# A change to a kernel

A Trainium2 kernel in raw Bass. Each change is traced through the code before it is run; then its result is given, and at the end why.

## The inputs

From the reference program:

~~~python
kernel_name = 'mk_adj_resnorm_d2_adj_r2_b5f724'
~~~

The reference program's inputs, by name, type and shape:

~~~text
x: float32 [64, 128, 256]
adj: int32 [64, 128, 128]
L0_gnn_W_proj: float32 [256, 256]
L0_gnn_W_att: float32 [8, 64]
L0_gnn_b_att: float32 [8]
L1_gnn_attn_w: float32 [3, 512]
L1_gnn_attn_b: float32 [3]
L1_gnn_W1: float32 [3, 256, 1024]
L1_gnn_b1: float32 [3, 1024]
L1_gnn_W2: float32 [3, 1024, 256]
L1_gnn_b2: float32 [3, 256]
L1_gnn_g1: float32 [3, 256]
L1_gnn_beta1: float32 [3, 256]
L1_gnn_g2: float32 [3, 256]
L1_gnn_beta2: float32 [3, 256]
~~~

## The kernel

This version passes the check below. Parts that the changes do not touch are left out, as marked.

~~~python
from contextlib import ExitStack
from itertools import cycle
import concourse.bass as bass
from concourse import mybir
F32 = mybir.dt.float32
F32R = mybir.dt.float32r
BF16 = mybir.dt.bfloat16
I32 = mybir.dt.int32
ALU = mybir.AluOpType
ACT = mybir.ActivationFunctionType
AX_X = mybir.AxisListType.X
EPS = 1e-5
SLOPE = 0.2
MASKED = -(2.0 ** 100)
def graph_network(nc, x, adj, w_proj, w_att, b_att, attn_w, attn_b, W1, b1, W2, b2,
                  g1, beta1, g2, beta2, out):
    B, N, D = x.shape
    H, K2 = w_att.shape
    KH = K2 // 2
    L = attn_w.shape[0]
    F = W1.shape[2]
    P = N
    G = 4
    S = 2
    TURNS = B // (G * S)
    KD = D // P
    FT = F // P
    NG = G * N
    assert P == 128 and NG == 512 and H * KH == D and KD == 2
    SLOTS = S * L
    HF = FT // 2
    R = 2
    assert (SLOTS * FT) % R == 0
    SPAN = 3 * FT
    X_AT = [g for g in range(G)]
    SCORE_AT = [5 + 4 * (h // 2) + h % 2 for h in range(H)]
    EXP_AT = [8 + 4 * p for p in range(H // 2)]
    TURN_AT = [11 + 4 * (h // 2) + h % 2 for h in range(H - 2)] + [21, 22]
    TAKE_AT = [TURN_AT[2 * p + 1] + 2 for p in range(H // 2)]
    bank_uses = sorted([(at, "x", g) for g, at in enumerate(X_AT)] +
                       [(at, "score", h) for h, at in enumerate(SCORE_AT)] +
                       [(at, "probs", h) for h, at in enumerate(TURN_AT)])
    USES = len(bank_uses)
    use_index = {(kind, i): j for j, (_, kind, i) in enumerate(bank_uses)}
    SD_AT, SCORES_AT, PROBS_AT, SUM_AT = 2, 3, 5, 6
    KEEP_AT = 5
    END_AT = 4
    with ExitStack() as ctx:
        def sb(name, shape, dt=F32):
            return ctx.enter_context(nc.sbuf_tensor(name, shape, dt))
        def sem(name):
            return ctx.enter_context(nc.semaphore(name))
        w1_hi, w1_lo = (sb(f"w1_{p}", [P, L, KD, F], F32R) for p in ("hi", "lo"))
        w2_hi, w2_lo = (sb(f"w2_{p}", [P, L, FT, D], F32R) for p in ("hi", "lo"))
        PW = D + 2 * H
        wp_hi, wp_lo = (sb(f"wp_{p}", [P, KD, PW], F32R) for p in ("hi", "lo"))
# ... lines 57 to 61 left out
        NB, NK = L * FT, L * KD
# ... lines 63 to 71 left out
        MARKS = 16
# ... lines 73 to 75 left out
        xin = sb("xin", [P, S, G, D])
        x0 = sb("x0", [P, S, G, D])
        xs = sb("xs", [P, S, G, D])
        final = sb("final", [P, G, D])
        adj_in = sb("adj_in", [P, G, N], I32)
        edge0 = sb("edge0", [P, S, G, N], BF16)
# ... lines 82 to 88 left out
        hT_hi, hT_lo = (sb(f"hT_{p}", [P, NG], F32R) for p in ("hi", "lo"))
        w0 = sb("w0", [P, 4, NG])
        w1 = sb("w1", [P, NG])
        sd = sb("sd", [P, 2 * G])
        rows1 = sb("rows1", [32 + 2 * G, P], F32R)
        top0 = sb("top0", [P, 4, G])
        top1 = sb("top1", [P, G])
        row_max0, row_max1, neg_max0, neg_max1 = (sb(k, [P, G]) for k in
                                                  ("row_max0", "row_max1", "neg_max0", "neg_max1"))
        sums0 = sb("sums0", [P, 2, G, 2])
        sums1 = sb("sums1", [P, G])
        recip0 = sb("recip0", [P, G, 2])
        recip1 = sb("recip1", [P, G])
        NORMS = ("l0", "n1", "n2", "end")
        stats = {k: sb(f"stats_{k}", [P, G, 6]) for k in NORMS}
        meanvar = {k: sb(f"meanvar_{k}", [P, G, 2]) for k in NORMS}
        vareps = {k: sb(f"vareps_{k}", [P, G]) for k in NORMS}
        rstd = {k: sb(f"rstd_{k}", [P, G]) for k in NORMS}
        stage = [w0[:, 0:2, :], w0[:, 2:4, :]]
        watt_b = xs[:, 0, 0:2, :].rearrange("p a b -> p (a b)")[:, 0:H * K2].rearrange("p (h k) -> p h k", h=H)
        prod = xs[:, 1, 0, :]
        wp_in = x0[:, 0, 0:KD, :]
        wsum = x0[:, 1, 0:KD, 0:2 * H]
        rows_in = xs[0:NB + 2 * NK, 1, 1, 0:P]
        b2_b = xs[:, 0, 0:L, :]
        bank = [ctx.enter_context(nc.psum_tensor(f"bank{i}", [P, 512], F32)) for i in range(8)]
        U0, U1, V0, V1, Z, T, HB, HO = bank
# ... lines 116 to 118 left out
        HI_BY_ACT = 8
        def half(bank_, g):
            return bank_[:, (g % 2) * D:(g % 2) * D + D]
# ... lines 122 to 150 left out
        s_recip0 = sem("pair_recip")
# ... lines 152 to 164 left out
        s_pT_hi = sem("probsT_hi")
        s_pT_lo = sem("probsT_lo")
# ... lines 167 to 180 left out
        s_aff_step = sem("x_scaled")
        s_aff = sem("x_ready")
        s_sum = {k: sem(f"{k}_sum") for k in NORMS}
        s_stat = {k: sem(f"{k}_stats") for k in NORMS}
        s_var = {k: sem(f"{k}_meanvar") for k in NORMS}
        s_eps = {k: sem(f"{k}_vareps") for k in NORMS}
        s_rstd = {k: sem(f"{k}_rstd") for k in NORMS}
        s_norm = {k: sem(f"{k}_norm") for k in NORMS}
        s_out = sem("out_stored")
        PER = {"l0": S, "n1": SLOTS, "n2": SLOTS, "end": S}
        block = ctx.enter_context(nc.Block())
        def f32(ap):
            return ap.bitcast(F32)
        def spread(ap, shape):
            return ap.broadcast_to(shape)
        def wait_after_start(engine, semaphore, value):
            if not (isinstance(value, int) and value <= 0):
                engine.wait_ge(semaphore, value)
        def vector_waits(dve, semaphore, value):
            dve.wait_ge(semaphore, value)
            dve.memset(dve_mark[:, next(dve_marks)], 0.0)
        def pool_waits(pool, semaphore, value):
            pool.wait_ge(semaphore, value)
            pool.tensor_tensor(pool_mark[:, next(pool_marks)], half_neg[:, 0:1], half_neg[:, 0:1], ALU.mult)
        def all_partitions(ap, n):
            return ap.rearrange("(o n) -> o n", o=1).broadcast_to([P, n])
        def weight_blocks():
            for l in range(L):
                for part in range(KD):
                    yield True, l, part
                for part in range(2):
                    yield False, l, part
        blocks = list(weight_blocks())
        def stage_flat(b):
            return stage[b % 2].rearrange("p a n -> p (a n)")
        def weight_dst(b, t1, t2):
            up, l, part = blocks[b]
            if up:
                return t1[:, l, part, :]
            return t2[:, l, part * HF:(part + 1) * HF, :].rearrange("p f d -> p (f d)")
        @block.sync
        def _(sp):
# ... lines 223 to 234 left out
            def load_x(it, d, s):
                g0 = it * (S * G) + (d * S + s) * G
                sp.dma_start(xin[:, s, :, :], x[bass.ds(g0, G), :, :].rearrange("g p d -> p g d"))\
                  .then_inc(s_x[s], 16)
            def load_adj(it, d, s):
                g0 = it * (S * G) + (d * S + s) * G
                sp.dma_start(adj_in[:, :, :], adj[bass.ds(g0, G), :, :].rearrange("g p d -> p g d"))\
                  .then_inc(s_adj, 16)
            def store(it, d, s):
                g0 = it * (S * G) + (d * S + s) * G
                sp.wait_ge(s_norm["end"], it * (S * G) + (d * S + s + 1) * G)
                sp.dma_start(out[bass.ds(g0, G), :, :].rearrange("g p d -> p g d"), final[:, :, :])\
                  .then_inc(s_out, 16)
            def load_next(it, d, s):
                if s == 0:
# ... lines 250 to 267 left out
            for d in (TURNS - 2, TURNS - 1):
                for s in range(S):
                    store(0, d, s)
            sp.wait_ge(s_out, 16 * S * TURNS)
        @block.gpsimd
        def _(pool):
# ... lines 274 to 293 left out
            def edges(t, s):
                wait_after_start(pool, s_h_w, t * (S * H) - (S - 1 - s) * H)
                pool_waits(pool, s_adj, t * (16 * S) + 16 * (s + 1))
                pool.tensor_scalar(edge0[:, s, :, :], adj_in[:, :, :], 0.0, MASKED, ALU.is_le, ALU.mult)\
                    .then_inc(s_edge0, 1)
            def self_edges(t, s):
                pool.wait_ge(s_edge0, t * S + s + 1)
                wait_after_start(pool, s_w, t * SLOTS - (S - 1 - s))
                pool.tensor_tensor(edge1[:, s, :, :], edge0[:, s, :, :],
                                   spread(off_diag[:, :].rearrange("p (o n) -> p o n", o=1), [P, G, N]),
                                   ALU.mult).then_inc(s_edge1, 1)
            def inverse_root(t, kind, n):
                pool.wait_ge(s_eps[kind], t * PER[kind] + n + 1)
                pool.tensor_tensor(rstd[kind][:, :], vareps[kind][:, :], half_neg[:, :], ALU.pow)\
                    .then_inc(s_rstd[kind], 1)
            def residual(t, n, g):
                l, s = n // S, n % S
                pool.wait_ge(s_nT, t * (SLOTS * KD) + (n + 1) * KD)
                pool.tensor_tensor(xs[:, s, g, :], xs[:, s, g, :], gamma1[:, l, :], ALU.mult)\
                    .then_inc(s_res_step, 1)
                pool.wait_ge(s_res_step, t * (SLOTS * G) + n * G + g + 1)
                pool.tensor_tensor(xs[:, s, g, :], xs[:, s, g, :], shift1[:, l, :], ALU.add).then_inc(s_res, 1)
            def affine(t, n, g):
                l, s = n // S, n % S
                if n + S < SLOTS:
                    pool.wait_ge(s_sd, t * (SLOTS * G) + (n + S) * G + g + 1)
                else:
                    pool.wait_ge(s_norm["n2"], t * (SLOTS * G) + n * G + g + 1)
                pool.tensor_tensor(xs[:, s, g, :], xs[:, s, g, :], gamma2[:, l, :], ALU.mult)\
                    .then_inc(s_aff_step, 1)
                pool.wait_ge(s_aff_step, t * (SLOTS * G) + n * G + g + 1)
                pool.tensor_tensor(xs[:, s, g, :], xs[:, s, g, :], shift2[:, l, :], ALU.add)\
                    .then_inc(s_aff, 1)
            def slot(t, n, ff=True, before=True, after=True):
                pt, pn = (t, n - 1) if n else (t - 1, SLOTS - 1)
                if ff:
                    residual(t, n, 0)
                    if before:
                        inverse_root(pt, "n2", pn)
                    if n == 0:
                        inverse_root(t, "l0", 1)
                    if n == 3 and after:
                        inverse_root(t + 1, "l0", 0)
                    for g in range(1, G):
                        residual(t, n, g)
                    if before:
                        for g in range(G):
                            affine(pt, pn, g)
                        if pn >= SLOTS - S:
                            inverse_root(pt, "end", pn - (SLOTS - S))
                elif n == 3:
                    inverse_root(t + 1, "l0", 0)
                if after and n % 3 == 0:
                    edges(t + 1, n // 3)
                if after and n in (4, 5):
                    self_edges(t + 1, n - 4)
                if (ff and n + 1 < SLOTS) or (n + 1 == SLOTS and after):
                    mt, m = (t, n + 1) if n + 1 < SLOTS else (t + 1, 0)
                    inverse_root(mt, "n1", m)
            for n in range(SLOTS):
                slot(-1, n, ff=False, before=False)
            slot(0, 0, before=False)
            with pool.Fori(0, TURNS - 2) as it:
                for n in range(1, SLOTS):
                    slot(it, n)
                slot(it + 1, 0)
            for n in range(1, SLOTS):
                slot(TURNS - 2, n)
            for n in range(SLOTS):
                slot(TURNS - 1, n, after=False)
            inverse_root(TURNS - 1, "n2", SLOTS - 1)
            for g in range(G):
                affine(TURNS - 1, SLOTS - 1, g)
            inverse_root(TURNS - 1, "end", S - 1)
        @block.scalar
        def _(act):
# ... lines 370 to 380 left out
            for b, (up, l, part) in enumerate(blocks):
                act.wait_ge(s_stage[b % 2], 16 * (b // 2 + 1))
                if up:
                    act.wait_ge(s_cols, 1)
                    c = NB + l * KD + part
                    act.activation(weight_dst(b, w1_hi, w2_hi), stage_flat(b), ACT.Identity,
                                   scale=cols[:, c:c + 1]).then_inc(s_hi_done, 1)
                else:
                    act.activation(weight_dst(b, w1_hi, w2_hi), stage_flat(b), ACT.Copy)\
                       .then_inc(s_hi_done, 1)
            def xT_hi(t, s, g):
                act.wait_ge(s_hb, t * (S * USES) + s * USES + use_index["x", g] + 1)
                h = slice((g % 2) * KD * P, (g % 2 + 1) * KD * P)
                act.activation(hT_hi[:, h], HB[:, 0:KD * P], ACT.Copy).then_inc(s_xT_hi, 1)
            def xh_parts(t, s, g):
                act.wait_ge(s_proj, t * (S * G) + s * G + g + 1)
                act.activation(rows0[0:2 * H, g * P:(g + 1) * P], HO[0:2 * H, D:D + P], ACT.Identity,
                               bias=batt[:, :])
                act.activation(xh_hi[:, g, :], HO[:, 0:D], ACT.Copy).then_inc(s_xh_hi, 1)
            def head_exp(t, s, h):
                act.wait_ge(s_h_w, t * (S * H) + s * H + h + 1)
                for g in range(G):
                    c = slice(g * P, (g + 1) * P)
                    ins = act.activation(w0[:, h % 4, c], w0[:, h % 4, c], ACT.Exp, bias=top0[:, h % 4, g:g + 1],
                                         accum_out=sums0[:, h // 2 % 2, g, h % 2:h % 2 + 1])
                ins.then_inc(s_h_p, 1)
            def head_probsT_hi(t, s, h):
                act.wait_ge(s_hb, t * (S * USES) + s * USES + use_index["probs", h] + 1)
                act.activation(hT_hi[:, :], HB[:, :], ACT.Copy).then_inc(s_hT_hi, 1)
            def keep(t, s):
                act.wait_ge(s_xa_lo, t * SLOTS + s + 1)
                wait_after_start(act, s_sum["end"], t * (S * G) - (S - 1 - s) * G)
                act.activation(x0[:, s, :, :], xin[:, s, :, :], ACT.Copy).then_inc(s_kept, 1)
            def sdT_hi(t, m):
                act.wait_ge(s_sdT, t * SLOTS + m + 1)
                act.activation(rows1[0:2 * G, :], T[0:2 * G, 0:P], ACT.Copy).then_inc(s_sdT_hi, 1)
            def exponential(t, m):
                act.wait_ge(s_w, t * SLOTS + m + 1)
                for g in range(G):
                    c = slice(g * P, (g + 1) * P)
                    ins = act.activation(w1[:, c], w1[:, c], ACT.Exp, bias=top1[:, g:g + 1],
                                         accum_out=sums1[:, g:g + 1])
                ins.then_inc(s_p, 1)
            def probsT_hi(t, m):
                act.wait_ge(s_pT, t * SLOTS + m + 1)
                act.activation(nT_hi[:, 0, :], T[:, :], ACT.Copy).then_inc(s_pT_hi, 1)
            def nT_hi_parts(t, m):
                for k in range(KD):
                    act.wait_ge(s_nT, t * (SLOTS * KD) + m * KD + k + 1)
                    act.activation(nT_hi[:, k, :], [Z, T][k][:, :], ACT.Copy).then_inc(s_nT_hi, 1)
            def heads_step(t, s, step):
                for g in range(G):
                    if step == X_AT[g] + 1:
                        xT_hi(t, s, g)
                    if step == X_AT[g] + 2:
                        xh_parts(t, s, g)
                for h in range(H):
                    if step == TURN_AT[h] + 1:
                        head_probsT_hi(t, s, h)
                    if step == EXP_AT[h // 2]:
                        head_exp(t, s, h)
            def slot(t, n, ff=True, after=True):
                has_m = (ff and n + 1 < SLOTS) or (n + 1 == SLOTS and after)
                mt, m = (t, n + 1) if n + 1 < SLOTS else (t + 1, 0)
                for f in range(FT):
                    if ff:
                        e = n * FT + f
                        act.wait_ge(s_up, t * (SLOTS * FT) + e + 1)
                        b = bias1[:, (n // S) * FT + f:(n // S) * FT + f + 1]
                        wait_after_start(act, s_g_lo, t * (SLOTS * FT) + e - 1)
                        act.activation(g_full[:, f % 2, :], up_bank[f % 2][:, :], ACT.Gelu, bias=b)\
                           .then_inc(s_g, 1)
                        if f < HI_BY_ACT:
                            wait_after_start(act, s_down, t * (SLOTS * FT) + e - R + 1)
                            act.activation(G_hi[:, e % R, :], up_bank[f % 2][:, :], ACT.Gelu, bias=b)\
                               .then_inc(s_g_hi, 1)
                    if after:
                        heads_step(t + 1, n // 3, n % 3 * FT + f)
                    if has_m:
                        if f == SD_AT + 1:
                            sdT_hi(mt, m)
                        if f == PROBS_AT:
                            exponential(mt, m)
                        if f == PROBS_AT + 1:
                            probsT_hi(mt, m)
                    if f == KEEP_AT and n == 0 and ff:
                        keep(t, 1)
                    if f == KEEP_AT and n + 1 == SLOTS and after:
                        keep(t + 1, 0)
                if has_m:
                    nT_hi_parts(mt, m)
            for n in range(SLOTS):
                slot(-1, n, ff=False)
            slot(0, 0)
            with act.Fori(0, TURNS - 2) as it:
                for n in range(1, SLOTS):
                    slot(it, n)
                slot(it + 1, 0)
            for n in range(1, SLOTS):
                slot(TURNS - 2, n)
            for n in range(SLOTS):
                slot(TURNS - 1, n, after=False)
        @block.tensor
        def _(pe):
            def split_matmul(dst, a_hi, a_lo, b_hi, b_lo, first, last):
                pe.matmul(dst, a_hi, b_hi, start=first, stop=False)
                pe.matmul(dst, a_hi, b_lo, start=False, stop=False)
                return pe.matmul(dst, a_lo, b_hi, start=False, stop=last)
# ... lines 489 to 504 left out
            def heads_bank_free(t, s, use):
                wait_after_start(pe, s_hb_read, t * (S * USES) + s * USES + use_index[use])
# ... lines 507 to 527 left out
            def head_scores(t, s, h):
# ... lines 529 to 531 left out
                K = 32 + 2 * H
# ... lines 533 to 545 left out
            def head_sum(t, s, h):
                pe.wait_ge(s_hb_read, t * (S * USES) + s * USES + use_index["probs", h] + 1)
                pair = h // 2
                if pair and h % 2 == 0:
                    pe.wait_ge(s_taken, (t * S + s) * (H // 2) + pair)
                for g in range(G):
                    c = slice(g * P, (g + 1) * P)
# ... lines 553 to 556 left out
                mm.then_inc(s_head, 1)
            def heads_step(t, s, step):
                for g in range(G):
                    if step == X_AT[g] + 1:
                        project(t, s, g)
                for h in range(H):
                    if step == TURN_AT[h] + 1:
                        head_sum(t, s, h)
                for at, kind, i in bank_uses:
                    if step == at:
                        {"x": turn_x, "score": head_scores, "probs": turn_head}[kind](t, s, i)
            def turn_sd(t, m):
                pe.wait_ge(s_sd, t * (SLOTS * G) + (m + 1) * G)
                pe.transpose(T[0:2 * G, 0:P], sd[:, :], ident[:, :]).then_inc(s_sdT, 1)
            def scores(t, m):
                pe.wait_ge(s_sdT_lo, t * SLOTS + m + 1)
                K = 32 + 2 * G
                for g in range(G):
                    c = slice(g * P, (g + 1) * P)
                    pe.matmul(Z[:, c], spread(sel[0:K, G + g:G + g + 1], [K, P]), rows1[:, :], start=True, stop=False)
                    mm = pe.matmul(Z[:, c], rows1[:, :], spread(sel[0:K, g:g + 1], [K, P]), start=False, stop=True)
                mm.then_inc(s_z, 1)
            def turn_probs(t, m):
                pe.wait_ge(s_p, t * SLOTS + m + 1)
                for g in range(G):
                    c = slice(g * P, (g + 1) * P)
                    ins = pe.transpose(T[:, c], w1[:, c], ident[:, :])
                ins.then_inc(s_pT, 1)
            def aggregate(t, m, graphs):
                pe.wait_ge(s_xa_lo, t * SLOTS + m + 1)
                pe.wait_ge(s_pT_lo, t * SLOTS + m + 1)
                for g in graphs:
                    c = slice(g * P, (g + 1) * P)
                    split_matmul(half(agg_bank[g], g), nT_hi[:, 0, c], nT_lo[:, 0, c],
                                 xa_hi[:, g, :], xa_lo[:, g, :], True, True).then_inc(s_agg, 1)
            def turn_norm(t, m):
                for k in range(KD):
                    for g in range(G):
                        if k == 0:
                            pe.wait_ge(s_norm["n1"], t * (SLOTS * G) + m * G + g + 1)
                        ins = pe.transpose([Z, T][k][:, g * P:(g + 1) * P],
                                           xs[:, m % S, g, k * P:(k + 1) * P], ident[:, :])
                    ins.then_inc(s_nT, 1)
            def up(t, n, f):
                l = n // S
                e = n * FT + f
                c = slice(f * P, (f + 1) * P)
                if f == 0:
                    pe.wait_ge(s_nT_lo, t * (SLOTS * KD) + n * KD + 1)
                wait_after_start(pe, s_g_hi, t * (SLOTS * FT) + e - 1)
                for k in range(KD):
                    if f == 0 and k == KD - 1:
                        pe.wait_ge(s_nT_lo, t * (SLOTS * KD) + (n + 1) * KD)
                    mm = split_matmul(up_bank[f % 2][:, :], w1_hi[:, l, k, c], w1_lo[:, l, k, c],
                                      nT_hi[:, k, :], nT_lo[:, k, :], k == 0, k == KD - 1)
                mm.then_inc(s_up, 1)
            def down(t, n, f):
                l = n // S
                e = n * FT + f
                if f == 0:
                    wait_after_start(pe, s_sum["n2"], t * (SLOTS * G) + n * G)
                pe.wait_ge(s_g_lo, t * (SLOTS * FT) + e + 1)
                for g in range(G):
                    c = slice(g * P, (g + 1) * P)
                    mm = split_matmul(half(down_bank[g], g), G_hi[:, e % R, c], G_lo[:, e % R, c],
                                      w2_hi[:, l, f, :], w2_lo[:, l, f, :], f == 0 and g % 2 == 0, f == FT - 1 and g % 2 == 1)
                mm.then_inc(s_down, 1)
            def slot(t, n, ff=True, after=True):
                has_m = (ff and n + 1 < SLOTS) or (n + 1 == SLOTS and after)
                mt, m = (t, n + 1) if n + 1 < SLOTS else (t + 1, 0)
                if ff:
                    up(t, n, 0)
                    up(t, n, 1)
                for f in range(FT):
                    if ff:
                        if f + 2 < FT:
                            up(t, n, f + 2)
                        down(t, n, f)
                    if after:
                        heads_step(t + 1, n // 3, n % 3 * FT + f)
                    if has_m:
                        if f == SD_AT:
                            turn_sd(mt, m)
                        if f == SCORES_AT:
                            scores(mt, m)
                        if f == PROBS_AT:
                            turn_probs(mt, m)
                        if f == SUM_AT:
                            aggregate(mt, m, range(0, 2))
                        if f == SUM_AT + 1:
                            aggregate(mt, m, range(2, G))
                if has_m:
                    turn_norm(mt, m)
            for n in range(SLOTS):
                slot(-1, n, ff=False)
            slot(0, 0)
            with pe.Fori(0, TURNS - 2) as it:
                for n in range(1, SLOTS):
                    slot(it, n)
                slot(it + 1, 0)
            for n in range(1, SLOTS):
                slot(TURNS - 2, n)
            for n in range(SLOTS):
                slot(TURNS - 1, n, after=False)
        @block.vector
        def _(dve):
            steps = [0]
            def prep(ins):
                steps[0] += 1
                ins.then_inc(s_prep, 1)
                dve.wait_ge(s_prep, steps[0])
# ... lines 668 to 712 left out
            def low_part(dst, src, hi):
                return dve.tensor_tensor(dst, src, f32(hi), ALU.subtract)
            def xT_lo(t, s, g):
                dve.wait_ge(s_xT_hi, t * (S * G) + s * G + g + 1)
                h = slice((g % 2) * KD * P, (g % 2 + 1) * KD * P)
                low_part(hT_lo[:, h], HB[:, 0:KD * P], hT_hi[:, h]).then_inc(s_hb_read, 1)
            def xh_parts(t, s, g):
                dve.wait_ge(s_xh_hi, t * (S * G) + s * G + g + 1)
                c = slice(g * P, (g + 1) * P)
                dve.scalar_tensor_tensor(rows0[32:32 + 2 * H, c], HO[0:2 * H, D:D + P], batt[:, :],
                                         f32(rows0[0:2 * H, c]), ALU.add, ALU.subtract)
                low_part(xh_lo[:, g, :], HO[:, 0:D], xh_hi[:, g, :]).then_inc(s_xh_lo, 1)
            def head_exponents(t, s, h):
# ... lines 726 to 730 left out
                for g in range(G):
                    c = slice(g * P, (g + 1) * P)
                    ins = dve.tensor_tensor_reduce(out=w[:, c], in0=HB[:, c], in1=edge0[:, s, g, :], scale=1.0,
                                                   scalar=-3.0e38, op0=ALU.add, op1=ALU.max,
                                                   accum_out=row_max0[:, g:g + 1])
                ins.then_inc(s_h_max, 1)
                dve.wait_ge(s_h_max, count)
                dve.tensor_scalar(neg_max0[:, :], row_max0[:, :], -1.0, None, ALU.mult).then_inc(s_h_neg, 1)
                dve.wait_ge(s_h_neg, count)
                dve.scalar_tensor_tensor(top0[:, h % 4, :], neg_max0[:, :], SLOPE, neg_max0[:, :],
                                         ALU.mult, ALU.min).then_inc(s_hb_read, 1)
                dve.scalar_tensor_tensor(w, w, SLOPE, w, ALU.mult, ALU.max).then_inc(s_h_w, 1)
            def head_probsT_lo(t, s, h):
                dve.wait_ge(s_hT_hi, t * (S * H) + s * H + h + 1)
                low_part(hT_lo[:, :], HB[:, :], hT_hi[:, :]).then_inc(s_hb_read, 1)
            def take_pair(t, s, pair):
                count = (t * S + s) * (H // 2) + pair + 1
                dve.wait_ge(s_head, t * (S * H) + s * H + 2 * pair + 2)
                dve.reciprocal(recip0[:, :, :], sums0[:, pair % 2, :, :]).then_inc(s_recip0, 1)
                dve.wait_ge(s_recip0, count)
                o = (pair % 2) * D
                sums = HO[:, o:o + D]
                dve.tensor_tensor(sums.rearrange("p (x c) -> p x c", c=KH), sums.rearrange("p (x c) -> p x c", c=KH),
                                  spread(recip0[:, :, :].rearrange("p g (i o) -> p (g i) o", o=1), [P, 2 * G, KH]),
                                  ALU.mult).then_inc(s_scaled, 1)
                dve.wait_ge(s_scaled, count)
                c = slice(2 * pair * KH, 2 * (pair + 1) * KH)
                dve.scalar_tensor_tensor(xin[:, s, :, c], sums.rearrange("p (g c) -> p g c", g=G), 0.0,
                                         xin[:, s, :, c], ALU.max, ALU.add).then_inc(s_taken, 1)
            def row_stats(t, kind, n, g, rows, done, count):
                dve.wait_ge(done, count)
                dve.bn_stats(stats[kind][:, g, :], rows).then_inc(s_stat[kind], 1)
            def mean_var(t, kind, n):
                for g in range(G):
                    if g == 0:
                        vector_waits(dve, s_stat[kind], t * (PER[kind] * G) + (n + 1) * G)
                    ins = dve.bn_aggr(meanvar[kind][:, g, :], stats[kind][:, g, :])
                ins.then_inc(s_var[kind], 1)
                dve.wait_ge(s_var[kind], t * PER[kind] + n + 1)
                dve.tensor_scalar(vareps[kind][:, :], meanvar[kind][:, :, 1], EPS, None, ALU.add)\
                   .then_inc(s_eps[kind], 1)
            def normalize(t, kind, n, g, rows):
                if g == 0:
                    dve.wait_ge(s_rstd[kind], t * PER[kind] + n + 1)
                dve.tensor_scalar(rows, rows, meanvar[kind][:, g, 0:1], rstd[kind][:, g:g + 1],
                                  ALU.subtract, ALU.mult).then_inc(s_norm[kind], 1)
            def heads_stats(t, s):
                for g in range(G):
                    row_stats(t, "l0", s, g, xin[:, s, g, :], s_taken, (t * S + s + 1) * (H // 2))
                mean_var(t, "l0", s)
            def heads_norm(t, s):
                for g in range(G):
                    normalize(t, "l0", s, g, xin[:, s, g, :])
            def heads_step(t, s, step):
                for pair in range(H // 2):
                    if step == TAKE_AT[pair]:
                        take_pair(t, s, pair)
                for g in range(G):
                    if step == X_AT[g] + 2:
                        xh_parts(t, s, g)
                for at, kind, i in bank_uses:
                    if step == at + 1:
                        {"x": xT_lo, "score": head_exponents, "probs": head_probsT_lo}[kind](t, s, i)
            def gelu_parts(t, n, f):
                e = n * FT + f
                count = t * (SLOTS * FT) + e + 1
                if f >= HI_BY_ACT:
                    dve.wait_ge(s_g, count)
                    wait_after_start(dve, s_down, count - R)
                    dve.tensor_copy(G_hi[:, e % R, :], g_full[:, f % 2, :]).then_inc(s_g_hi, 1)
                dve.wait_ge(s_g_hi, count)
                low_part(G_lo[:, e % R, :], g_full[:, f % 2, :], G_hi[:, e % R, :]).then_inc(s_g_lo, 1)
            def src_dst(t, m, g):
                l, s = m // S, m % S
                rows = (xin if l == 0 else xs)[:, s, g, :]
                if l == 0:
                    dve.wait_ge(s_norm["l0"], t * (S * G) + s * G + g + 1)
                else:
                    dve.wait_ge(s_norm["n2"], t * (SLOTS * G) + (m - S) * G + g + 1)
                if g:
                    dve.wait_ge(s_sd, t * (SLOTS * G) + m * G + g)
                dve.tensor_tensor_reduce(out=w1[:, 0:D], in0=rows, in1=attw[:, l, 0:D], scale=1.0,
                                         scalar=attb[:, l:l + 1], op0=ALU.mult, op1=ALU.add,
                                         accum_out=sd[:, g:g + 1])
                dve.tensor_tensor_reduce(out=w1[:, D:2 * D], in0=rows, in1=attw[:, l, D:2 * D], scale=1.0,
                                         scalar=0.0, op0=ALU.mult, op1=ALU.add,
                                         accum_out=sd[:, G + g:G + g + 1]).then_inc(s_sd, 1)
            def sdT_lo(t, m):
                dve.wait_ge(s_sdT_hi, t * SLOTS + m + 1)
                low_part(rows1[32:32 + 2 * G, :], T[0:2 * G, 0:P], rows1[0:2 * G, :]).then_inc(s_sdT_lo, 1)
            def xa_parts(t, m):
                l, s = m // S, m % S
                src = (xin if l == 0 else xs)[:, s, :, :]
                if l == 0:
                    dve.wait_ge(s_norm["l0"], t * (S * G) + (s + 1) * G)
                else:
                    dve.wait_ge(s_aff, t * (SLOTS * G) + (m - S + 1) * G)
                wait_after_start(dve, s_agg, t * (SLOTS * G) + m * G)
                dve.tensor_copy(xa_hi[:, :, :], src).then_inc(s_xa_hi, 1)
                dve.wait_ge(s_xa_hi, t * SLOTS + m + 1)
                low_part(xa_lo[:, :, :], src, xa_hi[:, :, :]).then_inc(s_xa_lo, 1)
            def exponents(t, m):
                count = t * SLOTS + m + 1
                if m < S:
                    vector_waits(dve, s_edge1, t * S + m + 1)
                vector_waits(dve, s_z, count)
                for g in range(G):
                    c = slice(g * P, (g + 1) * P)
                    ins = dve.tensor_tensor_reduce(out=w1[:, c], in0=Z[:, c], in1=edge1[:, m % S, g, :], scale=1.0,
                                                   scalar=-3.0e38, op0=ALU.add, op1=ALU.max,
                                                   accum_out=row_max1[:, g:g + 1])
                ins.then_inc(s_max, 1)
                dve.wait_ge(s_max, count)
                dve.tensor_scalar(neg_max1[:, :], row_max1[:, :], -1.0, None, ALU.mult).then_inc(s_neg, 1)
                dve.wait_ge(s_neg, count)
                dve.scalar_tensor_tensor(top1[:, :], neg_max1[:, :], SLOPE, neg_max1[:, :], ALU.mult, ALU.min)
                dve.scalar_tensor_tensor(w1[:, :], w1[:, :], SLOPE, w1[:, :], ALU.mult, ALU.max).then_inc(s_w, 1)
            def probsT_lo(t, m):
                dve.wait_ge(s_pT_hi, t * SLOTS + m + 1)
                low_part(nT_lo[:, 0, :], T[:, :], nT_hi[:, 0, :]).then_inc(s_pT_lo, 1)
            def attention_sums(t, m, graphs):
                l, s = m // S, m % S
                if 0 in graphs:
                    if l == 0:
                        dve.wait_ge(s_kept, t * S + m + 1)
                    dve.wait_ge(s_p, t * SLOTS + m + 1)
                    dve.reciprocal(recip1[:, :], sums1[:, :]).then_inc(s_recip, 1)
                    dve.wait_ge(s_recip, t * SLOTS + m + 1)
                dve.wait_ge(s_agg, t * (SLOTS * G) + m * G + graphs[-1] + 1)
                for g in graphs:
                    dve.scalar_tensor_tensor(xs[:, s, g, :], half(agg_bank[g], g), recip1[:, g:g + 1],
                                             (x0 if l == 0 else xs)[:, s, g, :], ALU.mult, ALU.add)\
                       .then_inc(s_sum["n1"], 1)
                for g in graphs:
                    row_stats(t, "n1", m, g, xs[:, s, g, :], s_sum["n1"], t * (SLOTS * G) + m * G + g + 1)
            def attention_norm(t, m):
                for g in range(G):
                    normalize(t, "n1", m, g, xs[:, m % S, g, :])
            def nT_lo_parts(t, m):
                for k in range(KD):
                    dve.wait_ge(s_nT_hi, t * (SLOTS * KD) + m * KD + k + 1)
                    low_part(nT_lo[:, k, :], [Z, T][k][:, :], nT_hi[:, k, :]).then_inc(s_nT_lo, 1)
            def feed_forward_sum(t, n, g):
                s = n % S
                dve.wait_ge(s_down, t * (SLOTS * FT) + (n + 1) * FT)
                dve.wait_ge(s_res, t * (SLOTS * G) + n * G + g + 1)
                dve.tensor_tensor(xs[:, s, g, :], half(down_bank[g], g), xs[:, s, g, :], ALU.add)\
                   .then_inc(s_sum["n2"], 1)
            def feed_forward_stats(t, n):
                for g in range(G):
                    row_stats(t, "n2", n, g, xs[:, n % S, g, :], s_sum["n2"], t * (SLOTS * G) + n * G + g + 1)
                mean_var(t, "n2", n)
            def feed_forward_norm(t, n):
                for g in range(G):
                    normalize(t, "n2", n, g, xs[:, n % S, g, :])
            def end_sum(t, s):
                wait_after_start(dve, s_out, t * (16 * S) + 16 * s)
                for g in range(G):
                    dve.wait_ge(s_aff, t * (SLOTS * G) + (SLOTS - S + s) * G + g + 1)
                    dve.tensor_tensor(final[:, g, :], xs[:, s, g, :], x0[:, s, g, :], ALU.add)\
                       .then_inc(s_sum["end"], 1)
                for g in range(G):
                    row_stats(t, "end", s, g, final[:, g, :], s_sum["end"], t * (S * G) + s * G + g + 1)
                mean_var(t, "end", s)
            def end_norm(t, s):
                for g in range(G):
                    normalize(t, "end", s, g, final[:, g, :])
            def slot(t, n, ff=True, before=True, after=True):
                has_m = (ff and n + 1 < SLOTS) or (n + 1 == SLOTS and after)
                mt, m = (t, n + 1) if n + 1 < SLOTS else (t + 1, 0)
                pt, pn = (t, n - 1) if n else (t - 1, SLOTS - 1)
                ends = ff and before and pn >= SLOTS - S
                if n == 0:
                    ht, hs, has_heads = t, 1, ff
                else:
                    ht, hs, has_heads = t + 1, 0, n == 3 and after
                for f in range(FT):
                    if ff:
                        gelu_parts(t, n, f)
                    if f == 0:
                        if ff and before:
                            feed_forward_norm(pt, pn)
                        if has_heads:
                            heads_step(ht, hs, SPAN)
                            heads_stats(ht, hs)
                    if f == 1 and has_heads:
                        heads_norm(ht, hs)
                    if has_m and f in (SD_AT - 1, SD_AT):
                        for g in range(2 * (f - SD_AT + 1), 2 * (f - SD_AT + 2)):
                            src_dst(mt, m, g)
                    if has_m:
                        if f == SD_AT + 1:
                            sdT_lo(mt, m)
                        if f == SCORES_AT + 1:
                            exponents(mt, m)
                            xa_parts(mt, m)
                        if f == PROBS_AT + 1:
                            probsT_lo(mt, m)
                        if f == SUM_AT + 1:
                            attention_sums(mt, m, range(0, 2))
                    if after:
                        heads_step(t + 1, n // 3, n % 3 * FT + f)
                    if ends and f == END_AT:
                        end_sum(pt, pn - (SLOTS - S))
                    if ends and f == END_AT + 2:
                        end_norm(pt, pn - (SLOTS - S))
                if has_m:
                    attention_sums(mt, m, range(2, G))
                    mean_var(mt, "n1", m)
                if ff:
                    for g in range(0, 2):
                        feed_forward_sum(t, n, g)
                if has_m:
                    attention_norm(mt, m)
                if ff:
                    for g in range(2, G):
                        feed_forward_sum(t, n, g)
                if has_m:
                    nT_lo_parts(mt, m)
                if ff:
                    feed_forward_stats(t, n)
            for n in range(SLOTS):
                slot(-1, n, ff=False, before=False)
            slot(0, 0, before=False)
            with dve.Fori(0, TURNS - 2) as it:
                for n in range(1, SLOTS):
                    slot(it, n)
                slot(it + 1, 0)
            for n in range(1, SLOTS):
                slot(TURNS - 2, n)
            for n in range(SLOTS):
                slot(TURNS - 1, n, after=False)
            feed_forward_norm(TURNS - 1, SLOTS - 1)
            end_sum(TURNS - 1, S - 1)
            end_norm(TURNS - 1, S - 1)
_INS = ['x', 'adj', 'L0_gnn_W_proj', 'L0_gnn_W_att', 'L0_gnn_b_att', 'L1_gnn_attn_w', 'L1_gnn_attn_b',
        'L1_gnn_W1', 'L1_gnn_b1', 'L1_gnn_W2', 'L1_gnn_b2', 'L1_gnn_g1', 'L1_gnn_beta1', 'L1_gnn_g2',
        'L1_gnn_beta2']
_OUTS = [((64, 128, 256), 'float32')]
def kernel(**inputs):
    import numpy as _np
    import concourse.bacc as _bacc
    from concourse import mybir as _mybir
# ... lines 974 to 976 left out
    for name in _INS:
        a = _np.ascontiguousarray(inputs[name])
        arrays[f"in_{name}_dram"] = a
        args.append(nc.dram_tensor(f"in_{name}_dram", a.shape, _mybir.dt.from_np(a.dtype),
                                   kind="ExternalInput").ap())
    for i, (shape, dtype) in enumerate(_OUTS):
        dt = _mybir.dt.from_np(_np.dtype(dtype))
        args.append(nc.dram_tensor(f"out_{i}_dram", shape, dt, kind="ExternalOutput").ap())
# ... lines 985 to 988 left out
~~~

## The check

Each version is built for the chip and then run in the instruction-level simulator with its race detector on. The run must end, and the outputs must be finite and agree with the reference within bounds. A version can fail by a data race, a semaphore race, a deadlock, NaN or inf, wrong values, a read of memory that it has not written, or a refusal by the build. The simulator fills memory that was never written with NaN and refuses most reads of bytes that still belong to an earlier tile.

## Change 1, to the kernel above

~~~diff
--- before.py
+++ after.py
@@ -31,20 +31,22 @@
     HF = FT // 2
     R = 2
     assert (SLOTS * FT) % R == 0
+    SD_AT, PROBS_AT, SUM_AT = 2, 5, 6
+    KEEP_AT = 5
+    END_AT = 4
     SPAN = 3 * FT
     X_AT = [g for g in range(G)]
-    SCORE_AT = [5 + 4 * (h // 2) + h % 2 for h in range(H)]
-    EXP_AT = [8 + 4 * p for p in range(H // 2)]
-    TURN_AT = [11 + 4 * (h // 2) + h % 2 for h in range(H - 2)] + [21, 22]
+    SCORE_AT = [5, 8, 9, 10, 11, 17, 18, 19]
+    EXP_AT = [PROBS_AT] + 4 * [FT + PROBS_AT] + 3 * [2 * FT + PROBS_AT]
+    TURN_AT = [6, 13, 14, 15, 16, 21, 22, 23]
     TAKE_AT = [TURN_AT[2 * p + 1] + 2 for p in range(H // 2)]
     bank_uses = sorted([(at, "x", g) for g, at in enumerate(X_AT)] +
                        [(at, "score", h) for h, at in enumerate(SCORE_AT)] +
                        [(at, "probs", h) for h, at in enumerate(TURN_AT)])
     USES = len(bank_uses)
+    LATE = 2
+    assert max(TAKE_AT) < SPAN + LATE and H == 8
     use_index = {(kind, i): j for j, (_, kind, i) in enumerate(bank_uses)}
-    SD_AT, SCORES_AT, PROBS_AT, SUM_AT = 2, 3, 5, 6
-    KEEP_AT = 5
-    END_AT = 4
     with ExitStack() as ctx:
         def sb(name, shape, dt=F32):
             return ctx.enter_context(nc.sbuf_tensor(name, shape, dt))
@@ -193,6 +195,12 @@
             return ap.bitcast(F32)
         def spread(ap, shape):
             return ap.broadcast_to(shape)
+        def late_stream(t, n, ff, after):
+            if n == 0 and ff:
+                return t, S - 1
+            if n == 3 and after:
+                return t + 1, 0
+            return None
         def wait_after_start(engine, semaphore, value):
             if not (isinstance(value, int) and value <= 0):
                 engine.wait_ge(semaphore, value)
@@ -437,11 +445,10 @@
                 for h in range(H):
                     if step == TURN_AT[h] + 1:
                         head_probsT_hi(t, s, h)
-                    if step == EXP_AT[h // 2]:
-                        head_exp(t, s, h)
             def slot(t, n, ff=True, after=True):
                 has_m = (ff and n + 1 < SLOTS) or (n + 1 == SLOTS and after)
                 mt, m = (t, n + 1) if n + 1 < SLOTS else (t + 1, 0)
+                late, sd_at = late_stream(t, n, ff, after), SD_AT + (n == 0)
                 for f in range(FT):
                     if ff:
                         e = n * FT + f
@@ -454,15 +461,21 @@
                             wait_after_start(act, s_down, t * (SLOTS * FT) + e - R + 1)
                             act.activation(G_hi[:, e % R, :], up_bank[f % 2][:, :], ACT.Gelu, bias=b)\
                                .then_inc(s_g_hi, 1)
+                    if has_m and f == sd_at + 1:
+                        sdT_hi(mt, m)
+                    if has_m and f == PROBS_AT:
+                        exponential(mt, m)
+                    batch = [h for h in range(H) if EXP_AT[h] == n % 3 * FT + f and after]
+                    for h in batch[:1]:
+                        head_exp(t + 1, n // 3, h)
+                    if has_m and f == PROBS_AT:
+                        probsT_hi(mt, m)
+                    for h in batch[1:]:
+                        head_exp(t + 1, n // 3, h)
+                    if f < LATE and late:
+                        heads_step(*late, SPAN + f)
                     if after:
                         heads_step(t + 1, n // 3, n % 3 * FT + f)
-                    if has_m:
-                        if f == SD_AT + 1:
-                            sdT_hi(mt, m)
-                        if f == PROBS_AT:
-                            exponential(mt, m)
-                        if f == PROBS_AT + 1:
-                            probsT_hi(mt, m)
                     if f == KEEP_AT and n == 0 and ff:
                         keep(t, 1)
                     if f == KEEP_AT and n + 1 == SLOTS and after:
@@ -624,6 +637,7 @@
             def slot(t, n, ff=True, after=True):
                 has_m = (ff and n + 1 < SLOTS) or (n + 1 == SLOTS and after)
                 mt, m = (t, n + 1) if n + 1 < SLOTS else (t + 1, 0)
+                late, sd_at = late_stream(t, n, ff, after), SD_AT + (n == 0)
                 if ff:
                     up(t, n, 0)
                     up(t, n, 1)
@@ -632,12 +646,10 @@
                         if f + 2 < FT:
                             up(t, n, f + 2)
                         down(t, n, f)
-                    if after:
-                        heads_step(t + 1, n // 3, n % 3 * FT + f)
                     if has_m:
-                        if f == SD_AT:
+                        if f == sd_at:
                             turn_sd(mt, m)
-                        if f == SCORES_AT:
+                        if f == sd_at + 1:
                             scores(mt, m)
                         if f == PROBS_AT:
                             turn_probs(mt, m)
@@ -645,6 +657,10 @@
                             aggregate(mt, m, range(0, 2))
                         if f == SUM_AT + 1:
                             aggregate(mt, m, range(2, G))
+                    if f < LATE and late:
+                        heads_step(*late, SPAN + f)
+                    if after:
+                        heads_step(t + 1, n // 3, n % 3 * FT + f)
                 if has_m:
                     turn_norm(mt, m)
             for n in range(SLOTS):
@@ -900,32 +916,29 @@
                 mt, m = (t, n + 1) if n + 1 < SLOTS else (t + 1, 0)
                 pt, pn = (t, n - 1) if n else (t - 1, SLOTS - 1)
                 ends = ff and before and pn >= SLOTS - S
-                if n == 0:
-                    ht, hs, has_heads = t, 1, ff
-                else:
-                    ht, hs, has_heads = t + 1, 0, n == 3 and after
+                late, sd_at = late_stream(t, n, ff, after), SD_AT + (n == 0)
                 for f in range(FT):
+                    if has_m and f == PROBS_AT + 1:
+                        probsT_lo(mt, m)
                     if ff:
                         gelu_parts(t, n, f)
-                    if f == 0:
-                        if ff and before:
-                            feed_forward_norm(pt, pn)
-                        if has_heads:
-                            heads_step(ht, hs, SPAN)
-                            heads_stats(ht, hs)
-                    if f == 1 and has_heads:
-                        heads_norm(ht, hs)
-                    if has_m and f in (SD_AT - 1, SD_AT):
-                        for g in range(2 * (f - SD_AT + 1), 2 * (f - SD_AT + 2)):
-                            src_dst(mt, m, g)
+                    if f == 0 and ff and before:
+                        feed_forward_norm(pt, pn)
+                    if f < LATE and late:
+                        heads_step(*late, SPAN + f)
+                        if f == LATE - 1:
+                            heads_stats(*late)
+                    if f == LATE and late:
+                        heads_norm(*late)
                     if has_m:
-                        if f == SD_AT + 1:
+                        if f in (sd_at - 1, sd_at):
+                            for g in range(2 * (f - sd_at + 1), 2 * (f - sd_at + 2)):
+                                src_dst(mt, m, g)
+                        if f == sd_at + 1:
                             sdT_lo(mt, m)
-                        if f == SCORES_AT + 1:
+                        if f == sd_at + 2:
                             exponents(mt, m)
                             xa_parts(mt, m)
-                        if f == PROBS_AT + 1:
-                            probsT_lo(mt, m)
                         if f == SUM_AT + 1:
                             attention_sums(mt, m, range(0, 2))
                     if after:
~~~

### Trace

1. The diff, hunk by hunk.
 - Schedule constants: `SD_AT, PROBS_AT, SUM_AT`, `KEEP_AT` and `END_AT` move up and `SCORES_AT` goes. `SCORE_AT`, `EXP_AT` (now one entry per head) and `TURN_AT` change, so `TAKE_AT` and `use_index` change too. `LATE = 2` and an assert are added. This touches the order of uses of HB and HO, and w0, top0, sums0.
 - `late_stream` is a new helper that returns a (t, s) pair or None.
 - ACT `heads_step`: the `head_exp` call is removed.
 - ACT `slot`: `sdT_hi`, `exponential`, the first `head_exp` of a batch, `probsT_hi` and the other `head_exp` calls now all stand before `heads_step`. Late steps are added. Semaphores: s_h_w, s_h_p, s_pT_hi, s_xh_hi.
 - PE `slot`: `turn_sd` and `scores` follow `sd_at`, `heads_step` goes to the end of the trip, and late steps are added.
 - DVE `slot`: `probsT_lo` moves before `gelu_parts`, `heads_stats` and `heads_norm` move to f = 1 and 2, and `src_dst`, `sdT_lo` and `exponents` follow `sd_at`.

2. Sizes. `SUM_AT + 1` = 7 is a trip of `for f in range(FT)` that must exist, since the passing code issues half of its aggregation there, so FT is at least 8. The passing code's take for the last pair is at 22 + 2 = 24 and is issued as `heads_step(ht, hs, SPAN)`, so SPAN is 24 and FT is 8. `n // 3` must cover S = 2 streams over SLOTS, so SLOTS is 6.

3. The lists by number. `SCORE_AT` = 5, 8, 9, 10, 11, 17, 18, 19. `EXP_AT` = 5, 13, 13, 13, 13, 21, 21, 21. `TURN_AT` = 6, 13, 14, 15, 16, 21, 22, 23. Each has eight entries, as `H == 8` asks. `TAKE_AT` = 15, 17, 23, 25, and 25 < 26 meets the assert. The uses of HB fall on steps 0-3, 5, 6, 8-11, 13-19 and 21-23, all distinct, so USES = 20 and the sort is unambiguous.

4. Do the exponentials come after their exponents? DVE issues `head_exponents` where `step == at + 1`: steps 6, 9, 10, 11, 12, 18, 19, 20. Heads 1-4 are exponentiated on ACT at step 13 and heads 5-7 at step 21, after their DVE steps. Head 0 is exponentiated at step 5 while its exponents are issued at DVE step 6. A later step number alone is no fault, because the engines drift apart; what ACT still owes after that point decides it.

5. ACT in the first slot, `slot(-1, 0, ff=False)`. `late_stream(-1, 0, False, True)` is None, since `ff` is false and n is not 3. `has_m` is false, since n + 1 = 1 is not SLOTS. `after` is true, so the calls are for t + 1 = 0, s = 0, step = f.
 - f = 0: nothing.
 - f = 1: `xT_hi` g = 0.
 - f = 2: `xT_hi` g = 1, `xh_parts` g = 0.
 - f = 3: `xT_hi` g = 2, `xh_parts` g = 1.
 - f = 4: `xT_hi` g = 3, `xh_parts` g = 2.
 - f = 5: `batch` is [0], so `head_exp(0, 0, 0)` comes first. Only then does `heads_step(0, 0, 5)` issue `xh_parts` g = 3, as X_AT[3] + 2 = 5.
 Before `head_exp`, s_xh_hi therefore gets three increments from `.then_inc(s_xh_hi, 1)`.

6. What `head_exp(0, 0, 0)` waits for: `act.wait_ge(s_h_w, t * (S * H) + s * H + h + 1)`, that is s_h_w >= 1. It is a plain `wait_ge`, not skipped at the start. The one printed increment of s_h_w is the last line of `head_exponents`, on DVE.

7. DVE in the same slot. With `ff` false there is no `gelu_parts`, with `has_m` false no `probsT_lo`, and `late` is None. What remains is `heads_step(0, 0, f)`.
 - Step 5: `xh_parts` g = 3, which begins `dve.wait_ge(s_xh_hi, t * (S * G) + s * G + g + 1)` = 4.
 - Step 6: `head_exponents(0, 0, 0)`, which would raise s_h_w to 1.
 DVE's waits and instructions are one in-order stream, and the Trainium skill's overview says each engine has its own instruction stream and program counter. Step 6 is not reached until s_xh_hi is 4.

8. Closing the loop. ACT stands at s_h_w >= 1, before the `xh_parts` that gives the fourth s_xh_hi. DVE stands at s_xh_hi >= 4, before the `head_exponents` that gives the first s_h_w. Could another engine supply either? In the printed lines PE and Pool increment neither; Pool only waits on s_h_w in `edges`. The opening lines of `head_exponents` are left out, but `head_exponents` is itself queued behind DVE's wait, so they cannot release it; the body of `head_scores`, on PE, is partly left out too. In the passing version head 0 was exponentiated at step 8, after `xh_parts` at step 5, so this cycle is new.

9. Does a second cycle exist in a slot with `has_m`? Take n = 3, f = 5, with `ff` true. ACT does `exponential`, then `head_exp` for head 0 of stream 1, then `probsT_hi`. DVE at f = 6 begins with `probsT_lo`, waiting on s_pT_hi, before its step-6 `head_exponents`. The same kind of cycle stands there too, but the prologue stops first.

10. The remaining places, briefly.
 - w0 and top0 have four slots by h % 4. Head 4's exponents (DVE step 12) reuse slot 0 after head 0's turn (PE step 6). Its guard would be in the unprinted opening of `head_exponents`, so nothing is concluded.
 - sums0 has two slots by pair. ACT exponentiates head 4 (pair 2) at step 13 while pair 0 is taken at DVE step 15, and both use `sums0[:, 0, ...]`. Column `[g, 0]` holds head 0's sum until `dve.reciprocal` reads it. `head_exp` waits only on s_h_w of head 4, and no printed line orders its write after the step-15 reciprocal. This is a possible race or overwritten sum, later than step 5.
 - Moving `heads_stats` to f = 1 puts it after the step-25 take, and `sd_at` = 3 for n = 0 keeps `src_dst` at f = 2 and 3, after `heads_norm` at f = 2 in program order.
 - No new operand kinds or buffers appear, so nothing points to a refusal over space or legality.

11. Weighing. The ACT-DVE cycle at step 5 of the first slot holds on every schedule and precedes any use of pair 2's sums. The sums0 overlap ranks second and would not be reached. The forecast is a run that stops with ACT on s_h_w and DVE on s_xh_hi.

Verdict before the run: it deadlocks (chance of passing: 3 in 100).

### Result

The version deadlocked.

~~~text
DeadlockException: Deadlock detected!
simulate(): machine quiescent with 41 timeline(s) still parked — deadlock:
  core 0 I-1094: parked on SemWait { wait: SyncWait { sync_type: semaphore, id: 127, ant_name: Some("head_exponents"), wait_mode: sem_ge_imm, wait_value: Some(1), wait_reg: None }, receive_overhead_ns: 8 }
[cut]
~~~

## Trying a fix

Steps 5-8 found it: I-1094's wait on "head_exponents" for 1 is likely ACT's `s_h_w` wait; the message is cut after it. Head 0's exponential must follow ACT step 5 and, by step 9, `probsT_hi`; step 6 supplies both. Step 10's `sums0` overlap needs a third slot.

~~~diff
--- before.py
+++ after.py
@@ -38,5 +38,5 @@
     X_AT = [g for g in range(G)]
     SCORE_AT = [5, 8, 9, 10, 11, 17, 18, 19]
-    EXP_AT = [PROBS_AT] + 4 * [FT + PROBS_AT] + 3 * [2 * FT + PROBS_AT]
+    EXP_AT = [PROBS_AT + 1] + 4 * [FT + PROBS_AT] + 3 * [2 * FT + PROBS_AT]
     TURN_AT = [6, 13, 14, 15, 16, 21, 22, 23]
     TAKE_AT = [TURN_AT[2 * p + 1] + 2 for p in range(H // 2)]
@@ -98,5 +98,5 @@
         row_max0, row_max1, neg_max0, neg_max1 = (sb(k, [P, G]) for k in
                                                   ("row_max0", "row_max1", "neg_max0", "neg_max1"))
-        sums0 = sb("sums0", [P, 2, G, 2])
+        sums0 = sb("sums0", [P, 3, G, 2])
         sums1 = sb("sums1", [P, G])
         recip0 = sb("recip0", [P, G, 2])
@@ -411,5 +411,5 @@
                     c = slice(g * P, (g + 1) * P)
                     ins = act.activation(w0[:, h % 4, c], w0[:, h % 4, c], ACT.Exp, bias=top0[:, h % 4, g:g + 1],
-                                         accum_out=sums0[:, h // 2 % 2, g, h % 2:h % 2 + 1])
+                                         accum_out=sums0[:, h // 2 % 3, g, h % 2:h % 2 + 1])
                 ins.then_inc(s_h_p, 1)
             def head_probsT_hi(t, s, h):
@@ -763,5 +763,5 @@
                 count = (t * S + s) * (H // 2) + pair + 1
                 dve.wait_ge(s_head, t * (S * H) + s * H + 2 * pair + 2)
-                dve.reciprocal(recip0[:, :, :], sums0[:, pair % 2, :, :]).then_inc(s_recip0, 1)
+                dve.reciprocal(recip0[:, :, :], sums0[:, pair % 3, :, :]).then_inc(s_recip0, 1)
                 dve.wait_ge(s_recip0, count)
                 o = (pair % 2) * D
~~~

ACT now gives the fourth `s_xh_hi` and, in slots with `has_m`, `s_pT_hi` before waiting for head 0, so DVE reaches its step-6 exponents; the turn at PE step 6 follows. With three sum slots, pair 2 avoids pair 0, and pair 3 reuses slot 0 after the step-15 reciprocal. The third slot adds 32 bytes per partition to an unknown space total. Left-out guards of `project` and `head_exponents` remain the main risk. Chance of passing: 82 in 100.

The patched version passed the check.

The pass confirms that both parts together end the deadlock and give right values; neither was run alone, and the patched version was not run on a chip. The patch cures the fault. It gives up one part of the change: head 0's exponential no longer shares f = 5 with `exponential`. The tie of "head_exponents" to `s_h_w` guesses at a left-out declaration. No further place to mend shows in the printed lines.

## Why change 1 failed

The rule comes from the code's waits and the Trainium skill's overview: every engine has its own instruction stream, and they meet only through semaphores, so a wait must not depend on work behind it in its own stream. Before the change, `EXP_AT` held 8 for head 0, behind `xh_parts`, and DVE issued each take of a `sums0` slot before the exponents of the pair that reused the slot. The second rule is that a slot's read must come before the write that reuses it. A chip would hang too, since these are plain semaphore waits.

The trace in hindsight. The trace's forecast was right. Steps 5 to 8 decided it. The message's wait value of 1 fits the stop in the prologue, if "head_exponents" is `s_h_w`; it does not show DVE's wait. Step 10 understates the second fault: "This is a possible race or overwritten sum". Printed waits force the overwrite: ACT issues head 4's exponential at step 13, then `head_probsT_hi` for head 1 at step 14; DVE's `head_probsT_lo` waits for that before the step-15 `dve.reciprocal`. Head 0's column is already head 4's (not run). The patched version lacks this fault: `sums0` has three slots, and both accesses use the pair index modulo 3. Step 10's w0 point rests on left-out lines.

To carry over. When work in an unrolled schedule moves ahead of its neighbours on one engine, check that the semaphore it waits for does not depend on work now behind it in that same stream. Check too that a buffer indexed modulo its slots is read before the moved write reuses the slot.
